# A change to a kernel

A Trainium2 kernel in raw Bass. Each change is traced through the code before it is run; then its result is given, and at the end why.

## The inputs

The reference program's inputs, by name, type and shape:

~~~text
x: float32 [8, 1024, 128]
adj: float32 [8, 1024, 1024]
L0_gnn_W_t: float32 [128, 128]
L0_gnn_b_t: float32 [128]
L0_gnn_W_h: float32 [128, 128]
L0_gnn_theta: float32 [128, 128]
L0_ffn_Wr: float32 [128, 8]
L0_ffn_W1s: float32 [128, 512]
L0_ffn_b1s: float32 [512]
L0_ffn_W2s: float32 [512, 128]
L0_ffn_b2s: float32 [128]
L0_ffn_W1p: float32 [8, 128, 512]
L0_ffn_b1p: float32 [8, 512]
L0_ffn_W2p: float32 [8, 512, 128]
L0_ffn_b2p: float32 [8, 128]
L1_gnn_W_lin: float32 [128, 128]
L1_gnn_b_lin: float32 [128]
L1_gnn_W_q: float32 [128, 128]
L1_gnn_W_k: float32 [128, 128]
L1_gnn_ln_g: float32 [128]
L1_gnn_ln_b: float32 [128]
L1_ffn_W_fx: float32 [512, 128]
L1_ffn_b_fx: float32 [512]
L1_ffn_W_x: float32 [512, 128]
L1_ffn_b_x: float32 [512]
L1_ffn_W_slice: float32 [64, 64]
L1_ffn_b_slice: float32 [64]
L1_ffn_temperature: float32 [1, 8, 1, 1]
L1_ffn_hy_in_w: float32 [1168, 512]
L1_ffn_hy_conv_w: float32 [640, 3]
L1_ffn_hy_conv_b: float32 [640]
L1_ffn_hy_dt_bias: float32 [8]
L1_ffn_hy_A_log: float32 [8]
L1_ffn_hy_D: float32 [8]
L1_ffn_hy_fcD_w: float32 [8, 512]
L1_ffn_hy_norm_w: float32 [512]
L1_ffn_hy_out_w: float32 [512, 512]
L1_ffn_out_w: float32 [128, 512]
L1_ffn_out_b: float32 [128]
~~~

## The kernel

This version passes the check below. Parts that the changes do not touch are left out, as marked.

~~~python
import concourse.bass as bass
from concourse import mybir
from contextlib import ExitStack
fp32 = mybir.dt.float32
fp32r = mybir.dt.float32r
ALU = mybir.AluOpType
ACT = mybir.ActivationFunctionType
AX = mybir.AxisListType
P = 128
B, N, D = 8, 1024, 128
T = N // P
HALF = 512
NH = N // HALF
# ... lines 14 to 24 stand in the diff
ROW = D + 1
CAP = TOK + G
K_MAX = TOK // G
ROWS = E_N * CAP + E_N * G
NW, NR = 4, 6
i32, u32 = mybir.dt.int32, mybir.dt.uint32
class Chain:
    def __init__(self, eng, sem):
        self.eng, self.sem, self.base, self.n = eng, sem, 0, 0
    def at(self, base):
# ... lines 35 to 38 left out
    def wait(self):
        self.eng.wait_ge(self.sem, self.base + self.n)
# ... lines 41 to 53 left out
def wait(eng, sem, value):
    if not isinstance(value, int) or value > 0:
        eng.wait_ge(sem, value)
def tiled(x):
    return x.rearrange("(t p) d -> p t d", p=P)
def transposes(pe, out, src, ident):
    last = []
# ... lines 61 to 65 left out
class LayerNorm:
    def __init__(self, sb, sem):
        self.st = sb("st", [P, T, 6])
        self.sums = sb("sums", [P, T, 2])
# ... lines 70 to 75 left out
    def stats(self, dve, x, i, u):
        chain = Chain(dve, self.step)
        chain.at(3 * i)
        st, sums = self.st, self.sums
        for t in range(T):
            ins = dve.bn_stats(st[:, t, :], x[:, t, :])
        chain.link(ins)
        dve.tensor_tensor(sums[:, :, :], st[:, :, 1:3], st[:, :, 4:6], ALU.add)
        chain.link(dve.tensor_tensor(self.dm[:, :], st[:, :, 1], st[:, :, 4], ALU.subtract))
        dve.tensor_scalar(self.mean[u][:, :], sums[:, :, 0], 0.5, None, ALU.mult)
        dve.scalar_tensor_tensor(out=self.dm2[:, :], in0=self.dm[:, :], scalar=0.25, in1=self.dm[:, :],
                                 op0=ALU.mult, op1=ALU.mult)
        chain.link(dve.tensor_scalar(self.var[:, :], sums[:, :, 1], 1.0 / D, LN_EPS, ALU.mult, ALU.add))
        dve.tensor_tensor(self.ve[u][:, :], self.var[:, :], self.dm2[:, :], ALU.add).then_inc(self.var_ready, 1)
    def power(self, pool, power, i, u):
        pool.wait_ge(self.var_ready, i + 1)
        pool.tensor_tensor(self.rstd[u][:, :], self.ve[u][:, :], power[:, 0:T], ALU.pow).then_inc(self.rstd_ready, 1)
    def apply(self, dve, x, xn, i, u):
        dve.wait_ge(self.rstd_ready, i + 1)
        for t in range(T):
            ins = dve.tensor_scalar(xn[:, t, :], x[:, t, :], self.mean[u][:, t:t + 1], self.rstd[u][:, t:t + 1],
                                    ALU.subtract, ALU.mult)
        return ins
def setup_stage(nc, ident, done_sems):
    with ExitStack() as ctx:
        zeroed = ctx.enter_context(nc.semaphore("ident_zeroed"))
        done_sems.append(zeroed)
        block = ctx.enter_context(nc.Block())
        @block.gpsimd
        def _(pool):
            pool.memset(ident[:, :], 0.0).then_inc(zeroed, 1)
            pool.wait_ge(zeroed, 1)
# ... lines 108 to 114 stand in the diff
        def sem(name):
            done_sems.append(ctx.enter_context(nc.semaphore("a_" + name)))
            return done_sems[-1]
# ... lines 118 to 122 left out
        power = sb("power", [P, T])
# ... lines 124 to 128 left out
        X = [sb(f"X{u}", [P, T, D]) for u in range(2)]
        R = [sb(f"R{u}", [P, T, D]) for u in range(2)]
        A = [sb(f"A{u}", [P, T * N]) for u in range(3)]
        xn, xnT = sb("xn", [P, T, D]), sb("xnT", [P, N])
        dpart = sb("dpart", [P, N])
# ... lines 134 to 140 stand in the diff
        O, E = sb("O", [P, T, D]), sb("E", [P, T, D])
        S = [[sb(f"S{u}{k}", [P, T, ROW]) for k in range(2)] for u in range(3)]
        x2T = [sb(f"x2T{u}", [P, N]) for u in range(2)]
# ... lines 144 to 154 left out
        past, passed = sb("past", [P, ROUTED, E_N]), sb("passed", [P, ROUTED, E_N])
        expert_f, done_f, row_f = sb("expert_f", [P, ROUTED]), sb("done_f", [P, ROUTED]), sb("row_f", [P, ROUTED])
        expert_of, row_of = sb("expert_of", [P, ROUTED], i32), sb("row_of", [P, ROUTED], i32)
# ... lines 158 to 174 stand in the diff
        TP = ps("TP", [P, T, P])
        DG = ps("DG", [P, N])
        FG = ps("FG", [P, 2, HALF])
        AG = ps("AG", [P, N])
# ... lines 179 to 187 stand in the diff
        adj_loaded = [sem(f"adj_loaded{u}") for u in range(3)]
        n1 = LayerNorm(lambda n, s: sb("i" + n, s), lambda n: sem("i" + n))
        n2 = LayerNorm(lambda n, s: sb("j" + n, s), lambda n: sem("j" + n))
        shift1, shift2 = sem("shift1"), sem("shift2")
        xn_ready, xnT_psum, xnT_ready = sem("xn_ready"), sem("xnT_psum"), sem("xnT_ready")
# ... lines 193 to 195 left out
        agg_psum, agg_ready, out_psum = sem("agg_psum"), sem("agg_ready"), sem("out_psum")
        dif_ready, O_min, E_ready, out_ready = sem("dif_ready"), sem("O_min"), sem("E_ready"), sem("out_ready")
        mid_stored, xT_stored = sem("mid_stored"), sem("xT_stored")
# ... lines 199 to 201 left out
        slots_ready, table_ready, filled = sem("slots_ready"), sem("table_ready"), sem("filled")
        sent = [sem(f"sent{u}") for u in range(3)]
        dve_step = sem("dve_step")
        ws_loaded = sem("ws_loaded")
        wb_loaded = [sem(f"wb_loaded{u}") for u in range(NW)]
        xs_loaded = [sem(f"xs_loaded{u}") for u in range(3)]
        rows_loaded = [sem(f"rows_loaded{u}") for u in range(NR)]
        mid_loaded = [sem(f"mid_loaded{u}") for u in range(3)]
        xT_psum, xT_ready = sem("xT_psum"), sem("xT_ready")
# ... lines 211 to 232 stand in the diff
        def _(sp):
            sp.dma_start(X[0][:, :, :], tiled(x_in[0])).then_inc(x_loaded[0], 16)
            def load_x(i):
                wait(sp, xn_ready, i - 1)
                sp.dma_start(X[i % 2][:, :, :], tiled(x_in[i])).then_inc(x_loaded[i % 2], 16)
            def load_adj(i):
                if i >= 3:
                    sp.wait_ge(agg_psum, NH * (i - 2))
# ... lines 241 to 251 left out
            def store_xT(i):
                sp.wait_ge(x2T_ready, NH * i + NH)
                sp.dma_start(xT_all[i], x2T[i % 2][:, :]).then_inc(xT_stored, 16)
# ... lines 255 to 257 left out
            sp.dma_start(bias[:, :], b_t.rearrange("(a n) -> a n", a=1).to_broadcast([P, D])).then_inc(w_loaded, 16)
            sp.dma_start(Wg[:, :], Wr).then_inc(w_loaded, 16)
            load_x(1)
# ... lines 261 to 267 stand in the diff
                    load_x(i + 2)
                if i >= 2:
                    store_mid(i - 2)
                load_r(i)
# ... lines 272 to 303 stand in the diff
            for g in range(3):
                load_shared(g)
            store_mid(B - 2)
            store_xT(B - 2)
            for g in range(3, 6):
                load_shared(g)
# ... lines 310 to 344 stand in the diff
            n1.power(pool, power, 0, 0)
            pool.memset(keep[:, :, :], 1.0).then_inc(consts, 1)
            pool.iota(order_i[:, :, :], pattern=[[0, T], [-1, E_N]], base=E_N, channel_multiplier=0).then_inc(consts, 1)
            pool.iota(steps_i[:, :, :], pattern=[[0, E_N], [G, K_MAX]], base=0, channel_multiplier=0).then_inc(consts, 1)
            pool.iota(group_i[:, :], pattern=[[1, ROUTED]], base=0, channel_multiplier=0).then_inc(consts, 1)
# ... lines 350 to 356 stand in the diff
            def norm_power(i):
                pool.wait_ge(deg_ready, i + 1)
                pool.tensor_tensor(norm[i % 2][:, :], deg[:, :], power[:, :], ALU.pow).then_inc(norm_ready, 1)
            def scatter(i, part):
# ... lines 361 to 380 left out
            scatter(B - 3, range(8))
            n2.power(pool, power, B - 1, (B - 1) % 2)
# ... lines 383 to 388 stand in the diff
                pe.wait_ge(xn_ready, i + 1)
                pe.wait_ge(deg_ready, i + 1)
                for mm in transposes(pe, TP, xn, ident):
# ... lines 392 to 436 left out
            def degree_transposes(i):
# ... lines 438 to 440 left out
                elif i == 1:
                    pe.wait_ge(xnT_ready, NH)
                transposes(pe, TP, dpart[:, :].rearrange("p (t n) -> p t n", t=T), ident)[-1].then_inc(degT_psum, 1)
            def aggregate(i, h):
                pe.wait_ge(FZ_ready, T * i + T)
                if i > 0:
                    pe.wait_ge(agg_ready, NH * (i - 1) + h + 1)
                for t in range(T):
# ... lines 449 to 474 stand in the diff
                elif g == 1:
# ... lines 476 to 487 stand in the diff
            degree_transposes(0)
            pe.wait_ge(w_loaded, 80)
            pe.wait_ge(consts, 10)
# ... lines 491 to 520 left out
            up(4)
            down(3)
# ... lines 523 to 529 stand in the diff
        @block.scalar
        def _(act):
            def copy_xnT(i):
                for h in range(NH):
                    act.wait_ge(xnT_psum, NH * i + h + 1)
# ... lines 535 to 570 left out
            def copy_agg(i, h):
# ... lines 572 to 574 left out
                act.activation(aggT[:, half(h)], AG[:, half(h)], ACT.Copy).then_inc(agg_ready, 1)
# ... lines 576 to 578 left out
            def gelu(g):
                w_wait(act, g)
                if g >= 2:
# ... lines 582 to 588 stand in the diff
            for i in range(B):
                copy_xnT(i)
# ... lines 591 to 619 left out
        def _(dve):
# ... lines 621 to 707 left out
            def make_table():
# ... lines 709 to 724 left out
                dve.tensor_tensor(row_of[:, :], row_f[:, :], expert_f[:, :], ALU.add).then_inc(table_ready, 1)
            def make_results():
                dve.wait_ge(table_ready, 1)
                link(dve.tensor_copy(place_f[:, :, :], slot_f[:, :, :]))
                link(dve.tensor_scalar(step_up[:, 1:E_N], n_groups[:, 0:E_N - 1], float(G), float(-CAP), ALU.mult, ALU.add))
# ... lines 730 to 756 stand in the diff
            stats_in(1)
            dve.wait_ge(w_loaded, 80)
            dve.wait_ge(consts, 10)
# ... lines 760 to 788 left out
            read_y(3)
            place(B - 1)
# ... lines 791 to 799 stand in the diff
UNITS = STEPS + LEAD
ADJ_BUFS = 4
SIDE = {0: ("k1", 0), 1: ("q1", 0), 2: ("deg1", -1), 3: ("y0", -2), 5: ("y1", -2), 6: ("x0", 0), 7: ("x1", 0),
        8: ("xn0", 1), 9: ("xn1", 1), 10: ("deg0", 0), 11: ("q0", 1), 13: ("k0", 1)}
def is_graph(i):
    return 0 <= i < B
def side_counts():
    order = [(what, 0) for what in ("xn0", "xn1", "q0", "k0")]
    for i in range(B + 2):
        for n in range(STEPS):
            what, shift = SIDE.get(n, (None, 0))
# ... lines 811 to 817 stand in the diff
        sem = lambda name: ctx.enter_context(nc.semaphore("c_" + name))
        W = sb("W", [P, 3, D])
        bias, gain, shift = sb("bias", [P, D]), sb("gain", [P, D]), sb("shift", [P, D])
        ones = sb("ones", [P, HD])
        power = sb("power", [P, T * HEADS])
# ... lines 823 to 829 stand in the diff
        DS = sb("DS", [P, HALF])
        deg, mask, raw = sb("deg", [P, T, HEADS]), sb("mask", [P, T, HEADS]), sb("raw", [P, T, HEADS])
        dis = [sb(f"dis{u}", [P, T, HEADS]) for u in range(2)]
        S = ps("S", [P, HEADS, HALF])
        YA = ps("YA", [P, NH, HALF])
        DG = ps("DG", [P, HALF])
        M = ps("M", [P, HALF])
        w_loaded, consts = sem("w_loaded"), sem("consts")
        x_loaded, r_loaded, stored = sem("x_loaded"), sem("r_loaded"), sem("stored")
# ... lines 839 to 845 stand in the diff
        ah_dve = sem("ah_dve")
        dg_psum, ds_ready, deg_ready, raw_ready = sem("dg_psum"), sem("ds_ready"), sem("deg_ready"), sem("raw_ready")
# ... lines 848 to 852 left out
        full = side_counts()
# ... lines 854 to 858 left out
        tiles = lambda half: slice(half * 4, half * 4 + 4)
# ... lines 860 to 862 left out
        def _(sp):
# ... lines 864 to 867 left out
            def load_adj(g):
                if g >= B * STEPS:
                    return
                i, n = divmod(g, STEPS)
                half, t = divmod(n, T)
                if g >= ADJ_BUFS:
# ... lines 874 to 889 stand in the diff
                    load_adj(STEPS * i + n + 2)
                    if n == 0 and is_graph(i + 1):
                        keep_x(i + 1)
                    if n == 2 and is_graph(i - 2):
                        wait(sp, out_ready, i - 2)
                        sp.dma_start(R[:, :, :], tiled(kept[i - 2])).then_inc(r_loaded, 16)
# ... lines 896 to 902 left out
        def _(pool):
            for done in done_sems:
                pool.sem_clear(done)
            limit = pool.to_reg(ROUTED * G - 1)
            pool.memset(power[:, :], -0.5).then_inc(consts, 1)
            pool.memset(ones[:, :], 1.0).then_inc(consts, 1)
            pool.wait_ge(w_loaded, 96)
            pool.wait_ge(consts, 1)
            wide = lambda a: a[:, :].unsqueeze(1).to_broadcast([P, T, D])
            def root(i, half):
                pool.wait_ge(deg_ready, 2 * i + half + 1)
                pool.tensor_tensor(raw[:, tiles(half), :], deg[:, tiles(half), :], power[:, :].rearrange(
# ... lines 915 to 921 stand in the diff
                            Gt[k][:, t, :], None, ys,
                            bass.IndirectOffsetOnAxis(ap=slots[:, k, T * i + t:T * i + t + 1], axis=0),
                            bounds_check=limit).then_inc(gathered, 16)
# ... lines 925 to 942 stand in the diff
                if is_graph(i - 2):
                    pool.wait_ge(r_loaded, 16 * (i - 1))
                    pool.tensor_tensor(R[:, :, :], R[:, :, :], wide(shift), ALU.add).then_inc(shifted, 1)
# ... lines 946 to 952 left out
        def _(pe):
            pe.wait_ge(w_loaded, 96)
            pe.wait_ge(consts, 2)
            def scores(i, n):
# ... lines 957 to 965 left out
                for h in range(HEADS):
                    rows = slice(h * HD, (h + 1) * HD)
# ... lines 968 to 993 left out
            def side(what, i):
# ... lines 995 to 997 left out
                if what[:-1] == "deg":
                    pe.wait_ge(ds_ready, NH * i + half + 1)
                    for c in range(4):
                        mm = pe.transpose(M[:, c * P:(c + 1) * P], DS[:, c * P:(c + 1) * P], ident[:, :])
                elif what[:-1] == "y":
                    pe.wait_ge(yT_ready, NH * i + half + 1)
# ... lines 1004 to 1010 stand in the diff
                    for c in range(4):
# ... lines 1012 to 1015 left out
                mm.then_inc(side_full, 1)
# ... lines 1017 to 1081 left out
        def _(dve):
            chain = Chain(dve, dve_step)
            dve.wait_ge(w_loaded, 96)
            dve.wait_ge(consts, 2)
            def multiply(g):
                dve.wait_ge(adj_loaded[g % ADJ_BUFS], 16 * (g // ADJ_BUFS + 1))
                dve.wait_ge(att_ready, g + 1)
                ah = AH[g % UNITS]
# ... lines 1090 to 1100 stand in the diff
                wait(dve, raw_ready, 2 * i + half - 1)
                dve.tensor_scalar(deg[:, tiles(half), :], found, 1.1754944e-38, None, ALU.max).then_inc(deg_ready, 1)
                dve.tensor_scalar(mask[:, tiles(half), :], found, 0.0, None, ALU.is_gt).then_inc(side_free, 1)
            def scale_X(i, half):
                dve.wait_ge(raw_ready, 2 * i + half + 1)
                dve.wait_ge(side_free, full[f"deg{half}", i])
# ... lines 1107 to 1138 left out
            def leak_qk(dst, i, name):
                dve.wait_ge(side_free, full[name, i])
                leak(dst[:, cols(int(name[-1]))]).then_inc(qk_ready, 1)
            def make_X(i, half):
                dve.wait_ge(side_full, full[f"x{half}", i])
                wait(dve, xs_ready, 2 * i)
                dve.tensor_tensor(XR[:, tiles(half), :], quarter(M[:, :]), bias[:, :].unsqueeze(1).to_broadcast([P, 4, D]),
# ... lines 1146 to 1153 stand in the diff
                for n in range(STEPS):
                    if n == 2 and is_graph(i - 1):
# ... lines 1156 to 1188 left out
SH, SP_, G_N = 8, 64, 64
# ... lines 1190 to 1196 left out
def slicing_stage(nc, x_in, W_x, b_xT, W_sliceT, b_slice, temperature, W_fxT, b_fx, ident, SWT, ST, scratch):
    with ExitStack() as ctx:
        sb = lambda name, shape, dt=fp32: ctx.enter_context(nc.sbuf_tensor("s_" + name, shape, dt))
        ps = lambda name, shape: ctx.enter_context(nc.psum_tensor("s_" + name, shape, fp32))
        sem = lambda name: ctx.enter_context(nc.semaphore("s_" + name))
# ... lines 1202 to 1207 left out
        power = sb("power", [P, T])
        X = sb("X", [P, T, D])
# ... lines 1210 to 1217 left out
        TP = ps("TP", [P, T, P])
# ... lines 1219 to 1221 left out
        w_loaded, consts, x_loaded = sem("w_loaded"), sem("consts"), sem("x_loaded")
        norm_in = LayerNorm(sb, sem)
        xn_ready, xnT_psum, xnT_ready = sem("xn_ready"), sem("xnT_psum"), sem("xnT_ready")
# ... lines 1225 to 1243 left out
            def load_x(i):
                wait(sp, xn_ready, i)
                sp.dma_start(X[:, :, :], tiled(x_in[i])).then_inc(x_loaded, 16)
# ... lines 1247 to 1400 left out
            def apply(i, u):
                norm_in.apply(dve, X, xn[u][:, :, 0:D], i, u).then_inc(xn_ready, 1)
# ... lines 1403 to 1458 left out
BP = B // 2
DTS = 2 * SH
def hydra_stage(nc, in_wT, conv_w, conv_b, dt_bias, A_log, Dp, fcD_wT, norm_w, hy_out_wT, out_wT, dA_rows, ident, ST, M):
    with ExitStack() as ctx:
        sb = lambda name, shape, dt=fp32: ctx.enter_context(nc.sbuf_tensor("h_" + name, shape, dt))
        sem = lambda name: ctx.enter_context(nc.semaphore("h_" + name))
# ... lines 1465 to 1472 left out
        power, ones = sb("power", [P, B]), sb("ones", [P, P])
        diag = sb("diag", [P, G_N])
        XC = sb("XC", [P, KT, ROWS_ALL])
# ... lines 1476 to 1737 left out
def deslicing_stage(nc, x_in, x_out, out_b, SWT, M):
    with ExitStack() as ctx:
        sb = lambda name, shape, dt=fp32: ctx.enter_context(nc.sbuf_tensor("o_" + name, shape, dt))
        sem = lambda name: ctx.enter_context(nc.semaphore("o_" + name))
        bias = sb("bias", [P, D])
        R = [sb(f"R{u}", [P, T, D]) for u in range(2)]
# ... lines 1744 to 1784 left out
def graph_transformer(nc, x, adjT, g0_W_t, g0_b_t, g0_W_h, g0_theta, Wr, expert_blobs, b2_rows,
# ... lines 1786 to 1789 left out
    stream = [nc.dram_tensor(f"stream{k}", [B, N, D], fp32).ap() for k in range(2)]
    xT_all = nc.dram_tensor("xT_all", [B, D, N], fp32).ap()
    sums = nc.dram_tensor("sums", [TOK, D], fp32).ap()
    rows = nc.dram_tensor("rows", [ROWS, ROW], fp32).ap()
    ys = nc.dram_tensor("ys", [ROUTED * G, D], fp32).ap()
    kept = nc.dram_tensor("kept", [B, N, D], fp32).ap()
    done_sems = []
# ... lines 1797 to 1808 stand in the diff
        slicing_stage(nc, stream[1], W_x, b_xT, W_sliceT, b_slice, temperature, W_fxT, b_fx, ident, SWT, ST, M)
        hydra_stage(nc, hy_in_wT, hy_conv_w, hy_conv_b, hy_dt_bias, hy_A_log, hy_D, hy_fcD_wT, hy_norm_w, hy_out_wT,
                    out_wT, dA_rows, ident, ST, M)
        deslicing_stage(nc, stream[1], out, out_b, SWT, M)
def laid_out(a):
# ... lines 1814 to 1820 left out
    blobs = np.concatenate([expert_blob(f("W1p"), f("b1p"), f("W2p")), expert_blob(f("W1s")[None], f("b1s")[None], f("W2s")[None])])
    b2_rows = np.concatenate([f("b2p"), f("b2s")[None]])
# ... lines 1823 to 1836 left out
def kernel(**inputs):
# ... lines 1838 to 1843 left out
    for i, a in enumerate(laid_out({name: _np.asarray(v) for name, v in inputs.items()})):
        a = _np.ascontiguousarray(a)
        arrays[f"in_{i}_dram"] = a
        args.append(nc.dram_tensor(f"in_{i}_dram", a.shape, _mybir.dt.from_np(a.dtype), kind="ExternalInput").ap())
# ... lines 1848 to 1851 left out
~~~

## The check

Each version is built for the chip and then run in the instruction-level simulator with its race detector on. The run must end, and the outputs must be finite and agree with the reference within bounds. A version can fail by a data race, a semaphore race, a deadlock, NaN or inf, wrong values, a read of memory that it has not written, or a refusal by the build. The simulator fills memory that was never written with NaN and refuses most reads of bytes that still belong to an earlier tile.

## Change 1, to the kernel above

~~~diff
--- before.py
+++ after.py
@@ -14,11 +14,13 @@
 LN_EPS = 1e-5
 E_N, F_N = 8, 512
 FT = F_N // P
+GS = 512
 G = 512
-RT = G // P
+RT, ST = G // P, GS // P
 TOK = B * N
 TILES = TOK // P
-SHARED = TOK // G
+SHARED = TOK // GS
+LEADING = 10
 ROUTED = 2 * TOK // G + E_N - 1
 GROUPS = SHARED + ROUTED
 BLOB = F_N + FT + FT * D
@@ -108,7 +110,8 @@
             pool.affine_select(out=ident[:, :], in_=ident[:, :], compare_op=ALU.not_equal, fill=1.0,
                                base=0, pattern=[[-1, P]], channel_multiplier=1).then_inc(zeroed, 1)
             pool.wait_ge(zeroed, 2)
-def front_stage(nc, x_in, x_mid, xT_all, sums, rows, ys, adjT, W_t, b_t, W_h, theta, Wr, blobs, b2_rows, ident, results, done_sems):
+def front_stage(nc, x_in, x_mid, xT_all, sums, rows, ys, kept, adjT, W_t, b_t, W_h, theta, Wr, blobs, b2_rows, ident, results, x0, gathered,
+                done_sems):
     with ExitStack() as ctx:
         sb = lambda name, shape, dt=fp32: ctx.enter_context(nc.sbuf_tensor("a_" + name, shape, dt))
         ps = lambda name, shape: ctx.enter_context(nc.psum_tensor("a_" + name, shape, fp32))
@@ -134,7 +137,7 @@
         dsum, deg = sb("dsum", [P, T]), sb("deg", [P, T])
         norm = [sb(f"norm{u}", [P, T]) for u in range(2)]
         shift = [sb(f"shift{k}", [P, T]) for k in range(2)]
-        F = sb("F", [P, T, D])
+        F = x0
         Hh = [sb(f"H{u}", [P, T, D]) for u in range(2)]
         Z = [sb(f"Z{u}", [P, T, D]) for u in range(2)]
         aggT = sb("aggT", [P, N])
@@ -158,17 +161,18 @@
         end_of = sb("end_of", [P, E_N], i32)
         slots = sb("slots", [P, 2, TILES], u32)
         place_f, move, step_up = sb("place_f", [P, 2, TILES]), sb("move", [P, 2, TILES]), sb("step_up", [P, E_N])
-        zero = sb("zero", [P, RT, ROW])
+        zero = sb("zero", [P, ROW])
         def carve(u, start, shape):
             size = shape[0] * (shape[1] if len(shape) > 1 else 1)
             flat = A[u][:, start:start + size]
             return flat if len(shape) == 1 else flat.rearrange("p (a b) -> p a b", a=shape[0])
         Ws = carve(2, 0, [BLOB])
-        hT = [carve(2, BLOB + u * FT * G, [FT, G]) for u in range(2)]
-        b2s = carve(2, BLOB + 2 * FT * G, [D])
-        xT = [carve(0, u * G, [G]) for u in range(3)]
-        Y = [carve(0, (3 + u) * G, [RT, D]) for u in range(3)]
-        Rr = [carve(0, (6 + u) * G, [RT, D]) for u in range(3)]
+        hT = [carve(2, BLOB + u * FT * GS, [FT, GS]) for u in range(2)]
+        b2s = carve(2, BLOB + 2 * FT * GS, [D])
+        pair = [carve(2, BLOB + 2 * FT * GS + D + k * T * D, [T, D]) for k in range(2)]
+        xT = [carve(0, u * GS, [GS]) for u in range(3)]
+        Y = [carve(0, (3 + u) * GS, [ST, D]) for u in range(3)]
+        Rr = [carve(0, (6 + u) * GS, [ST, D]) for u in range(3)]
         Wb = [carve(1, u * (BLOB + D), [BLOB]) for u in range(NW)]
         b2r = [carve(1, u * (BLOB + D) + BLOB, [D]) for u in range(NW)]
         Xr = [carve(1, NW * (BLOB + D) + u * RT * ROW, [RT, ROW]) for u in range(NR)]
@@ -179,9 +183,9 @@
         LG = FG[:, 0, 3 * D:3 * D + T * E_N].rearrange("p (t e) -> p t e", t=T)
         TT = FG[:, 0, 3 * D:3 * D + T * E_N].rearrange("p (e t) -> p e t", t=T)
         RK = FG[:, 0, 3 * D + T * E_N:4 * D].rearrange("p (e t) -> p e t", t=T)
-        UP = [DG[:, f * G:(f + 1) * G] for f in range(2)]
+        UP = [DG[:, f * HALF:(f + 1) * HALF] for f in range(2)]
         TX = AG[:, 0:G].rearrange("p (t n) -> p t n", t=RT)
-        YB = [AG[:, G:2 * G].rearrange("p (t n) -> p t n", t=RT), TP[:, RT:2 * RT, :]]
+        YB = [AG[:, HALF:2 * HALF].rearrange("p (t n) -> p t n", t=4), TP[:, 4:8, :]]
         w_loaded, consts = sem("w_loaded"), sem("consts")
         x_loaded = [sem(f"x_loaded{u}") for u in range(2)]
         r_loaded = [sem(f"r_loaded{u}") for u in range(2)]
@@ -211,22 +215,31 @@
         up_psum, h_ready, dn_psum = sem("up_psum"), sem("h_ready"), sem("dn_psum")
         y_read, y_ready = sem("y_read"), sem("y_ready")
         y_stored = [sem(f"y_stored{u}") for u in range(3)]
+        results_ready, pair_ready = sem("results_ready"), sem("pair_ready")
+        x0_loaded, x0_ready, x0_kept, x0_done = sem("x0_loaded"), sem("x0_ready"), sem("x0_kept"), sem("x0_done")
         block = ctx.enter_context(nc.Block())
         def bank(t):
             return DG[:, t % 2 * HALF:(t % 2 + 1) * HALF] if t % 4 < 2 else FG[:, t % 2, :]
         def adj(i):
             return A[i % 3][:, :].rearrange("p (t n) -> p t n", t=T)
-        def ring_count(g):
-            return 16 * (g // 3 + 1)
+        def is_routed(g):
+            return LEADING <= g < LEADING + ROUTED
+        def shared_of(g):
+            return g if g < LEADING else g - ROUTED
+        def size(g):
+            return G if is_routed(g) else GS
+        def shared_count(g):
+            return 16 * sum(1 for p in range(g % 3, g + 1, 3) if not is_routed(p))
         def w_of(g):
-            return Ws if g < SHARED else Wb[(g - SHARED) % NW]
+            return Wb[(g - LEADING) % NW] if is_routed(g) else Ws
         def w_wait(engine, g):
-            if g < SHARED:
+            if is_routed(g):
+                engine.wait_ge(wb_loaded[(g - LEADING) % NW], 32 * ((g - LEADING) // NW + 1))
+            else:
                 engine.wait_ge(ws_loaded, 32)
-            else:
-                engine.wait_ge(wb_loaded[(g - SHARED) % NW], 32 * ((g - SHARED) // NW + 1))
         def rows_of(g):
-            return Xr[(g - SHARED) % NR]
+            return Xr[(g - LEADING) % NR]
+        no_rows = zero[:, :].unsqueeze(1).to_broadcast([P, RT, ROW])
         half = lambda h: slice(h * HALF, (h + 1) * HALF)
         mid_rows = x_mid.rearrange("b n d -> (b n) d")
         @block.sync
@@ -261,7 +274,7 @@
             load_adj(1)
             sp.wait_ge(consts, 10)
             for e in range(E_N):
-                sp.dma_start(tiled(rows[E_N * CAP + e * G:E_N * CAP + (e + 1) * G, :]), zero[:, :, :]).then_inc(filled, 16)
+                sp.dma_start(tiled(rows[E_N * CAP + e * G:E_N * CAP + (e + 1) * G, :]), no_rows).then_inc(filled, 16)
             for i in range(B):
                 if i + 2 < B:
                     load_adj(i + 2)
@@ -272,32 +285,49 @@
                 if i >= 2:
                     store_xT(i - 2)
             def load_shared(g):
+                s = shared_of(g)
+                i, part = divmod(s, N // GS)
                 if g >= 3:
                     sp.wait_ge(up_psum, FT * (g - 2))
-                sp.wait_ge(xT_stored, 16 * (g // 2 + 1))
-                sp.dma_start(xT[g % 3], xT_all[g // 2, :, half(g % 2)]).then_inc(xs_loaded[g % 3], 16)
+                sp.wait_ge(xT_stored, 16 * (i + 1))
+                sp.dma_start(xT[g % 3], xT_all[i, :, bass.ts(part, GS)]).then_inc(xs_loaded[g % 3], 16)
                 if g >= 3:
                     sp.wait_ge(y_read, g - 2)
-                sp.wait_ge(mid_stored, 16 * (g // 2 + 1))
-                sp.dma_start(Rr[g % 3], tiled(mid_rows[bass.ts(g, G), :])).then_inc(mid_loaded[g % 3], 16)
-            def row_at(g):
-                return sp.value_load(row_of[0:1, g - SHARED:g - SHARED + 1], min_val=0, max_val=ROWS - G)
+                sp.wait_ge(mid_stored, 16 * (i + 1))
+                sp.dma_start(Rr[g % 3], tiled(mid_rows[bass.ts(s, GS), :])).then_inc(mid_loaded[g % 3], 16)
             def load_rows(g):
-                if g >= SHARED + NR:
+                if g >= LEADING + NR:
                     sp.wait_ge(y_ready, g - NR + 1)
-                sp.dma_start(rows_of(g), tiled(rows[bass.ds(row_at(g), G), :])).then_inc(rows_loaded[(g - SHARED) % NR], 16)
+                r = g - LEADING
+                at = sp.value_load(row_of[0:1, r:r + 1], min_val=0, max_val=ROWS - G)
+                sp.dma_start(rows_of(g), tiled(rows[bass.ds(at, G), :])).then_inc(rows_loaded[r % NR], 16)
             def load_w(g):
-                if g >= SHARED + NW:
+                if g >= LEADING + NW:
                     sp.wait_ge(dn_psum, g - NW + 1)
                     sp.wait_ge(y_read, g - NW + 1)
-                u = (g - SHARED) % NW
-                expert = sp.value_load(expert_of[0:1, g - SHARED:g - SHARED + 1], min_val=0, max_val=E_N - 1)
+                r = g - LEADING
+                u = r % NW
+                expert = sp.value_load(expert_of[0:1, r:r + 1], min_val=0, max_val=E_N - 1)
                 sp.dma_start(Wb[u], blobs[expert]).then_inc(wb_loaded[u], 16)
                 sp.dma_start(b2r[u], b2_rows[bass.ds(expert, 1), :].to_broadcast([P, D])).then_inc(wb_loaded[u], 16)
             def store_y(g):
                 sp.wait_ge(y_ready, g + 1)
-                to = sums[bass.ts(g, G), :] if g < SHARED else ys[bass.ts(g - SHARED, G), :]
-                sp.dma_start(tiled(to), Y[g % 3]).then_inc(y_stored[g % 3], 16)
+                to = ys[bass.ts(g - LEADING, G), :] if is_routed(g) else sums[bass.ts(shared_of(g), GS), :]
+                sp.dma_start(tiled(to), Y[g % 3][:, 0:size(g) // P, :]).then_inc(y_stored[g % 3], 16)
+            def begin_routed():
+                sp.wait_ge(table_ready, 1)
+                for e in range(E_N):
+                    end = sp.value_load(end_of[0:1, e:e + 1], min_val=0, max_val=E_N * CAP)
+                    sp.dma_start(tiled(rows[bass.ds(end, G), :]), no_rows).then_inc(filled, 16)
+                sp.wait_ge(agg_psum, NH * B)
+                for g in range(LEADING, LEADING + NW):
+                    load_w(g)
+            def begin_rows():
+                for i in range(3):
+                    sp.wait_ge(sent[i], 256 * len(range(i, B, 3)))
+                sp.wait_ge(filled, 32 * E_N)
+                for g in range(LEADING, LEADING + NR):
+                    load_rows(g)
             sp.wait_ge(agg_psum, NH * (B - 1))
             sp.dma_start(Ws, blobs[E_N]).then_inc(ws_loaded, 16)
             sp.dma_start(b2s, b2_rows[E_N:E_N + 1, :].to_broadcast([P, D])).then_inc(ws_loaded, 16)
@@ -310,35 +340,40 @@
                 store_y(g - 3)
             store_mid(B - 1)
             store_xT(B - 1)
-            for g in range(6, SHARED):
+            for g in range(6, LEADING):
                 load_shared(g)
                 store_y(g - 3)
-            sp.wait_ge(table_ready, 1)
-            for e in range(E_N):
-                end = sp.value_load(end_of[0:1, e:e + 1], min_val=0, max_val=E_N * CAP)
-                sp.dma_start(tiled(rows[bass.ds(end, G), :]), zero[:, :, :]).then_inc(filled, 16)
-            sp.wait_ge(agg_psum, NH * B)
-            for g in range(SHARED, SHARED + NW):
-                load_w(g)
-            store_y(SHARED - 3)
-            for i in range(3):
-                sp.wait_ge(sent[i], 256 * len(range(i, B, 3)))
-            sp.wait_ge(filled, 32 * E_N)
-            for g in range(SHARED, SHARED + NR):
-                load_rows(g)
-            store_y(SHARED - 2)
-            store_y(SHARED - 1)
-            for g in range(SHARED, GROUPS):
-                store_y(g)
-                if g + NW < GROUPS:
-                    load_w(g + NW)
-                if g + NR < GROUPS:
-                    load_rows(g + NR)
+            begin_routed()
+            store_y(LEADING - 3)
+            begin_rows()
+            store_y(LEADING - 2)
+            store_y(LEADING - 1)
+            for g in range(LEADING, GROUPS):
+                if is_routed(g):
+                    store_y(g)
+                    if is_routed(g + NW):
+                        load_w(g + NW)
+                    if is_routed(g + NR):
+                        load_rows(g + NR)
+                    if LEADING + ROUTED <= g + 3 < GROUPS:
+                        load_shared(g + 3)
+                else:
+                    if g + 3 < GROUPS:
+                        load_shared(g + 3)
+                    store_y(g)
+                    if g == LEADING + ROUTED:
+                        sp.wait_ge(y_stored[0], 16)
+                        sp.wait_ge(y_stored[1], 16)
+                        sp.dma_start(x0[:, :, :], tiled(sums[0:N, :])).then_inc(x0_loaded, 16)
+                    if g == GROUPS - 3:
+                        sp.wait_ge(x0_ready, 1)
+                        sp.dma_start(tiled(kept[0]), x0[:, :, :]).then_inc(x0_kept, 16)
+            sp.wait_ge(x0_kept, 16)
             for u in range(3):
                 sp.wait_ge(y_stored[u], 16 * len(range(u, GROUPS, 3)))
         @block.gpsimd
         def _(pool):
-            limit = pool.to_reg(ROWS - 1)
+            limit, ys_limit = pool.to_reg(ROWS - 1), pool.to_reg(ROUTED * G - 1)
             pool.memset(power[:, :], -0.5).then_inc(consts, 1)
             pool.memset(ones[:, :], 1.0).then_inc(consts, 1)
             pool.wait_ge(consts, 2)
@@ -350,7 +385,7 @@
             pool.iota(first_i[:, :], pattern=[[CAP, E_N]], base=0, channel_multiplier=0).then_inc(consts, 1)
             pool.affine_select(out=lower[:, :], in_=ones[:, :], compare_op=ALU.is_gt, fill=0.0, base=0,
                                pattern=[[1, P]], channel_multiplier=-1).then_inc(consts, 1)
-            pool.memset(zero[:, :, :], 0.0).then_inc(consts, 1)
+            pool.memset(zero[:, :], 0.0).then_inc(consts, 1)
             pool.wait_ge(consts, 9)
             pool.memset(keep[:, :, 0:1], 0.0).then_inc(consts, 1)
             n1.power(pool, power, 1, 1)
@@ -383,6 +418,20 @@
             scatter(B - 3, range(8, 16))
             for i in (B - 2, B - 1):
                 scatter(i, range(16))
+            last = LEADING + ROUTED - 1
+            pool.wait_ge(results_ready, 1)
+            for u in range(3):
+                pool.wait_ge(y_stored[u], 16 * len(range(u, last + 1, 3)))
+            for m in range(2 * T):
+                k, t = divmod(m, T)
+                pool.indirect_dma_start(pair[k][:, t, :], None, ys, bass.IndirectOffsetOnAxis(ap=results[:, k, t:t + 1], axis=0),
+                                        bounds_check=ys_limit).then_inc(gathered, 16)
+            pool.wait_ge(gathered, 256)
+            pool.tensor_tensor(pair[0], pair[0], pair[1], ALU.add).then_inc(pair_ready, 1)
+            pool.wait_ge(pair_ready, 1)
+            pool.wait_ge(x0_loaded, 16)
+            pool.tensor_tensor(x0[:, :, :], x0[:, :, :], pair[0], ALU.add).then_inc(x0_ready, 1)
+            n2.power(pool, power, B, 0)
         @block.tensor
         def _(pe):
             def x_transposes(i):
@@ -449,26 +498,27 @@
                     mm = pe.matmul(AG[:, half(h)], F[:, t, :], adj(i)[:, t, half(h)], start=(t == 0), stop=(t == T - 1))
                 mm.then_inc(agg_psum, 1)
             def row_transposes(g):
-                pe.wait_ge(rows_loaded[(g - SHARED) % NR], 16 * ((g - SHARED) // NR + 1))
-                if g > SHARED:
-                    pe.wait_ge(xT_ready, g - SHARED)
+                pe.wait_ge(rows_loaded[(g - LEADING) % NR], 16 * ((g - LEADING) // NR + 1))
+                if g > LEADING:
+                    pe.wait_ge(xT_ready, g - LEADING)
                 else:
                     pe.wait_ge(agg_ready, NH * B)
                 for t in range(RT):
                     mm = pe.transpose(TX[:, t, :], rows_of(g)[:, t, 0:D], ident[:, :])
                 mm.then_inc(xT_psum, 1)
             def up(g):
-                if g < SHARED:
-                    pe.wait_ge(xs_loaded[g % 3], ring_count(g))
+                n = size(g)
+                if is_routed(g):
+                    pe.wait_ge(xT_ready, g - LEADING + 1)
                 else:
-                    pe.wait_ge(xT_ready, g - SHARED + 1)
+                    pe.wait_ge(xs_loaded[g % 3], shared_count(g))
                 w_wait(pe, g)
                 for f in range(FT):
                     if g == 0 and f < 2:
                         pe.wait_ge(H_ready, T * B)
                     else:
                         pe.wait_ge(h_ready, FT * g + f - 1)
-                    pe.matmul(UP[f % 2], w_of(g)[:, f * P:(f + 1) * P], xT[g % 3], start=True, stop=True).then_inc(up_psum, 1)
+                    pe.matmul(UP[f % 2][:, 0:n], w_of(g)[:, f * P:(f + 1) * P], xT[g % 3][:, 0:n], start=True, stop=True).then_inc(up_psum, 1)
             def down(g):
                 if g >= 2:
                     pe.wait_ge(y_read, g - 1)
@@ -476,12 +526,13 @@
                     pe.wait_ge(dif_ready, B)
                 else:
                     pe.wait_ge(agg_ready, NH * B)
+                last = size(g) // P - 1
                 for f in range(FT):
                     pe.wait_ge(h_ready, FT * g + f + 1)
-                    for t in range(RT):
+                    for t in range(last + 1):
                         mm = pe.matmul(YB[g % 2][:, t, :], hT[g % 2][:, f, t * P:(t + 1) * P],
                                        w_of(g)[:, F_N + FT + f * D:F_N + FT + (f + 1) * D],
-                                       start=(f == 0 and t == 0), stop=(f == FT - 1 and t == RT - 1))
+                                       start=(f == 0 and t == 0), stop=(f == FT - 1 and t == last))
                 mm.then_inc(dn_psum, 1)
             pe.wait_ge(consts, 2)
             degrees(0)
@@ -523,7 +574,7 @@
             rank(B - 1)
             for g in range(5, GROUPS):
                 up(g)
-                if SHARED - 1 <= g < GROUPS - 1:
+                if is_routed(g + 1):
                     row_transposes(g + 1)
                 down(g - 1)
             down(GROUPS - 1)
@@ -582,7 +633,7 @@
                     act.wait_ge(dn_psum, g - 1)
                 for f in range(FT):
                     act.wait_ge(up_psum, FT * g + f + 1)
-                    act.activation(hT[g % 2][:, f, :], UP[f % 2], ACT.Gelu,
+                    act.activation(hT[g % 2][:, f, 0:size(g)], UP[f % 2][:, 0:size(g)], ACT.Gelu,
                                    bias=w_of(g)[:, F_N + f:F_N + f + 1]).then_inc(h_ready, 1)
             normalise_in(0)
             copy_dpart(0)
@@ -730,27 +781,29 @@
                 for e in range(1, E_N):
                     link(dve.tensor_scalar(move[:, :, :], slot_f[:, :, :], float(e * CAP), step_up[:, e:e + 1], ALU.is_ge, ALU.mult))
                     link(dve.tensor_tensor(place_f[:, :, :], place_f[:, :, :], move[:, :, :], ALU.add))
-                dve.tensor_copy(results[:, :, :], place_f[:, :, :])
+                dve.tensor_copy(results[:, :, :], place_f[:, :, :]).then_inc(results_ready, 1)
             def copy_x(g):
-                dve.wait_ge(xT_psum, g - SHARED + 1)
+                dve.wait_ge(xT_psum, g - LEADING + 1)
                 dve.wait_ge(up_psum, FT * (g - 2))
-                dve.tensor_copy(xT[g % 3], TX.rearrange("p t n -> p (t n)")).then_inc(xT_ready, 1)
+                dve.tensor_copy(xT[g % 3][:, 0:G], TX.rearrange("p t n -> p (t n)")).then_inc(xT_ready, 1)
             def read_y(g):
-                u = g % 3
+                u, tiles = g % 3, size(g) // P
                 dve.wait_ge(dn_psum, g + 1)
                 if g >= 3:
                     dve.wait_ge(y_stored[u], 16 * (g // 3))
-                if g < SHARED:
-                    dve.wait_ge(mid_loaded[u], ring_count(g))
-                    dve.tensor_tensor(Y[u], YB[g % 2], Rr[u], ALU.add).then_inc(y_read, 1)
-                    dve.wait_ge(y_read, g + 1)
-                    dve.tensor_tensor(Y[u], Y[u], b2s.unsqueeze(1).to_broadcast([P, RT, D]), ALU.add).then_inc(y_ready, 1)
-                else:
-                    dve.tensor_tensor(Y[u], YB[g % 2], b2r[(g - SHARED) % NW].unsqueeze(1).to_broadcast([P, RT, D]), ALU.add).then_inc(y_read, 1)
+                y, found = Y[u][:, 0:tiles, :], YB[g % 2][:, 0:tiles, :]
+                if is_routed(g):
+                    dve.tensor_tensor(y, found, b2r[(g - LEADING) % NW].unsqueeze(1).to_broadcast([P, tiles, D]),
+                                      ALU.add).then_inc(y_read, 1)
                     dve.wait_ge(y_read, g + 1)
                     for t in range(RT):
                         ins = dve.tensor_scalar(Y[u][:, t, :], Y[u][:, t, :], rows_of(g)[:, t, D:D + 1], None, ALU.mult)
                     ins.then_inc(y_ready, 1)
+                else:
+                    dve.wait_ge(mid_loaded[u], shared_count(g))
+                    dve.tensor_tensor(y, found, Rr[u], ALU.add).then_inc(y_read, 1)
+                    dve.wait_ge(y_read, g + 1)
+                    dve.tensor_tensor(y, y, b2s.unsqueeze(1).to_broadcast([P, tiles, D]), ALU.add).then_inc(y_ready, 1)
             stats_in(0)
             make_shift(n1, 0, 0, shift1)
             read_degrees(0)
@@ -791,9 +844,15 @@
             make_table()
             make_results()
             for g in range(4, GROUPS):
-                if SHARED <= g + 2 < GROUPS:
+                if is_routed(g + 2):
                     copy_x(g + 2)
+                if g == GROUPS - 2:
+                    dve.wait_ge(x0_ready, 1)
+                    n2.stats(dve, x0, B, 0)
                 read_y(g)
+            dve.wait_ge(x0_kept, 16)
+            n2.apply(dve, x0, x0, B, 0).then_inc(x0_done, 1)
+            dve.wait_ge(x0_done, 1)
 HEADS, HD = 4, D // 4
 STEPS = NH * T
 LEAD = 2
@@ -811,7 +870,8 @@
             if what and is_graph(i + shift):
                 order.append((what, i + shift))
     return {key: k + 1 for k, key in enumerate(order)}
-def attention_gnn_stage(nc, x_in, ys, slots, kept, x_out, adjT, W_lin, b_lin, W_q, W_k, ln_g, ln_b, ident, done_sems):
+def attention_gnn_stage(nc, x_in, ys, slots, kept, X, x_out, adjT, W_lin, b_lin, W_q, W_k, ln_g, ln_b, ident, gathered,
+                        done_sems):
     with ExitStack() as ctx:
         sb = lambda name, shape, dt=fp32: ctx.enter_context(nc.sbuf_tensor("c_" + name, shape, dt))
         ps = lambda name, shape: ctx.enter_context(nc.psum_tensor("c_" + name, shape, fp32))
@@ -823,7 +883,7 @@
         AH = [sb(f"AH{r}", [P, HEADS, HALF]) for r in range(UNITS)]
         A = [sb(f"A{b}", [P, HALF]) for b in range(ADJ_BUFS)]
         Q, K = sb("Q", [P, N]), sb("K", [P, N])
-        X, Y, R = sb("X", [P, T, D]), sb("Y", [P, T, D]), sb("R", [P, T, D])
+        Y, R = sb("Y", [P, T, D]), sb("R", [P, T, D])
         Gt = [sb(f"G{k}", [P, T, D]) for k in range(2)]
         xnT, YT = sb("xnT", [P, N]), sb("YT", [P, N])
         XR, XT = sb("XR", [P, T, D]), sb("XT", [P, T, D])
@@ -839,7 +899,7 @@
         adj_loaded = [sem(f"adj_loaded{b}") for b in range(ADJ_BUFS)]
         norm_in = LayerNorm(lambda n, s: sb("i" + n, s), lambda n: sem("i" + n))
         norm_y = LayerNorm(lambda n, s: sb("y" + n, s), lambda n: sem("y" + n))
-        gathered, pair_ready, x_ready, x_kept = sem("gathered"), sem("pair_ready"), sem("x_ready"), sem("x_kept")
+        pair_ready, x_ready, x_kept = sem("pair_ready"), sem("x_ready"), sem("x_kept")
         xn_ready = sem("xn_ready")
         side_full, side_free = sem("side_full"), sem("side_free")
         s_psum, att_ready = sem("s_psum"), sem("att_ready")
@@ -874,16 +934,13 @@
                     wait_multiplied(sp, g - ADJ_BUFS)
                 sp.dma_start(A[g % ADJ_BUFS][:, :], adjT[i, t * P:(t + 1) * P, cols(half)]).then_inc(adj_loaded[g % ADJ_BUFS], 16)
             def load_x(i):
-                if i > 0:
-                    sp.wait_ge(side_full, full["xn1", i - 1])
+                sp.wait_ge(side_full, full["xn1", i - 1])
                 sp.dma_start(X[:, :, :], tiled(x_in[i])).then_inc(x_loaded, 16)
             def keep_x(i):
-                sp.wait_ge(x_ready, i + 1)
+                sp.wait_ge(x_ready, i)
                 sp.dma_start(tiled(kept[i]), X[:, :, :]).then_inc(x_kept, 16)
-            load_x(0)
             for g in range(2):
                 load_adj(g)
-            keep_x(0)
             load_x(1)
             for i in range(B + 2):
                 for n in range(STEPS):
@@ -915,7 +972,7 @@
                     "p (t h) -> p t h", h=HEADS)[:, tiles(half), :], ALU.pow).then_inc(raw_ready, 1)
             def gather(i, part):
                 if is_graph(i):
-                    wait(pool, x_ready, i)
+                    wait(pool, x_ready, i - 1)
                     for m in part:
                         k, t = divmod(m, T)
                         pool.indirect_dma_start(
@@ -925,18 +982,15 @@
             def combine(i):
                 pool.wait_ge(gathered, 256 * i + 256)
                 pool.tensor_tensor(Gt[0][:, :, :], Gt[0][:, :, :], Gt[1][:, :, :], ALU.add).then_inc(pair_ready, 1)
-                pool.wait_ge(pair_ready, i + 1)
-                pool.wait_ge(x_loaded, 16 * i + 16)
+                pool.wait_ge(pair_ready, i)
+                pool.wait_ge(x_loaded, 16 * i)
                 pool.tensor_tensor(X[:, :, :], X[:, :, :], Gt[0][:, :, :], ALU.add).then_inc(x_ready, 1)
-            gather(0, range(16))
-            combine(0)
-            norm_in.power(pool, power, 0, 0)
             gather(1, range(16))
             combine(1)
             for i in range(B + 2):
                 gather(i + 2, range(4))
                 if is_graph(i + 1):
-                    norm_in.power(pool, power, i + 1, (i + 1) % 2)
+                    norm_in.power(pool, power, i, i % 2)
                 if is_graph(i - 1):
                     root(i - 1, 1)
                 gather(i + 2, range(4, 8))
@@ -1004,7 +1058,7 @@
                     for c in range(4):
                         mm = pe.transpose(M[:, c * P:(c + 1) * P], YT[:, (4 * half + c) * P:(4 * half + c + 1) * P], ident[:, :])
                 elif what[:-1] == "xn":
-                    pe.wait_ge(xn_ready, i + 1)
+                    wait(pe, xn_ready, i)
                     for c in range(4):
                         mm = pe.transpose(M[:, c * P:(c + 1) * P], X[:, 4 * half + c, :], ident[:, :])
                 elif what[:-1] == "x":
@@ -1090,11 +1144,11 @@
                 dve.tensor_tensor(ah[:, :, :], ah[:, :, :], A[g % ADJ_BUFS][:, :].unsqueeze(1).to_broadcast([P, HEADS, HALF]),
                                   ALU.mult).then_inc(ah_dve, 1)
             def stats_x(i):
-                dve.wait_ge(x_ready, i + 1)
-                norm_in.stats(dve, X, i, i % 2)
+                dve.wait_ge(x_ready, i)
+                norm_in.stats(dve, X, i - 1, (i - 1) % 2)
             def apply_x(i):
-                dve.wait_ge(x_kept, 16 * i + 16)
-                norm_in.apply(dve, X, X, i, i % 2).then_inc(xn_ready, 1)
+                dve.wait_ge(x_kept, 16 * i)
+                norm_in.apply(dve, X, X, i - 1, (i - 1) % 2).then_inc(xn_ready, 1)
             def read_degrees(i, half):
                 dve.wait_ge(side_full, full[f"deg{half}", i])
                 found = M[:, :].rearrange("p (c h k) -> p c h k", c=4, h=HEADS)[:, :, :, 0]
@@ -1146,8 +1200,6 @@
                                   ALU.add).then_inc(side_free, 1)
                 dve.wait_ge(side_free, full[f"x{half}", i])
                 chain.step(leak(flat(XR[:, tiles(half), :])))
-            stats_x(0)
-            apply_x(0)
             leak_qk(Q, 0, "q0")
             leak_qk(K, 0, "k0")
             for i in range(B + 2):
@@ -1797,12 +1849,15 @@
     dA_rows = nc.dram_tensor("dA_rows", [DTS, ROWS_ALL], fp32).ap()
     with ExitStack() as ctx:
         ident = ctx.enter_context(nc.sbuf_tensor("ident", [P, P], fp32))
-        slots = ctx.enter_context(nc.sbuf_tensor("slots", [P, 2, TILES], u32))
+        gathered = ctx.enter_context(nc.semaphore("gathered"))
         setup_stage(nc, ident, done_sems)
-        front_stage(nc, x, stream[0], xT_all, sums, rows, ys, adjT, g0_W_t, g0_b_t, g0_W_h, g0_theta, Wr, expert_blobs,
-                    b2_rows, ident, slots, done_sems)
-        attention_gnn_stage(nc, sums.rearrange("(b n) d -> b n d", b=B), ys, slots, kept, stream[1], adjT,
-                            g1_W_lin, g1_b_lin, g1_W_q, g1_W_k, g1_ln_g, g1_ln_b, ident, done_sems)
+        with ExitStack() as early:
+            slots = early.enter_context(nc.sbuf_tensor("slots", [P, 2, TILES], u32))
+            x0 = early.enter_context(nc.sbuf_tensor("x0", [P, T, D], fp32))
+            front_stage(nc, x, stream[0], xT_all, sums, rows, ys, kept, adjT, g0_W_t, g0_b_t, g0_W_h, g0_theta, Wr, expert_blobs,
+                        b2_rows, ident, slots, x0, gathered, done_sems)
+            attention_gnn_stage(nc, sums.rearrange("(b n) d -> b n d", b=B), ys, slots, kept, x0, stream[1], adjT,
+                                g1_W_lin, g1_b_lin, g1_W_q, g1_W_k, g1_ln_g, g1_ln_b, ident, gathered, done_sems)
         SWT = ctx.enter_context(nc.sbuf_tensor("SWT", [P, B, T, KT, P], fp32))
         M = ctx.enter_context(nc.sbuf_tensor("M", [P, B * KT * D], fp32))
         ST = ctx.enter_context(nc.sbuf_tensor("ST", [P, KT, B, G_N], fp32))
~~~

### Trace

1. Inventory of the diff, in order.
- Constants: `GS = 512`, `ST = 4`, `LEADING = 10`, `SHARED = 16`; ROUTED = 32+7 = 39, GROUPS = 55.
- Front signature: gains `kept`, `x0`, `gathered`. `F = x0`; `zero` shrinks to [P, ROW].
- Carves in A[0] and A[2] use GS; `pair` is new in A[2]. PSUM views UP and YB are restated.
- Six new front semaphores. Groups are reordered: shared 0-9, routed 10-48, shared 49-54.
- SP: `begin_routed`, `begin_rows`, a new store/load loop, the x0 load and the kept[0] store.
- Pool: gathers 16 row tiles for graph 0, adds them, runs `n2.power(…, B, 0)`.
- PE, ACT and DVE: indices and sizes; DVE gains stats and apply on x0.
- Attention: graph 0's prologue goes; counts of x_loaded, x_ready, x_kept, pair_ready, xn_ready and norm_in shift by one. `gathered` and X come from outside.
- Top level: `early` holds slots and x0.

2. Carves. A[u] has 8192 elements and BLOB = 512+4+512 = 1028. hT ends at 5124, b2s at 5252, and `pair` occupies 5252-7300, inside A[2] and apart from Ws, hT and b2s. A[0] uses 9*512 = 4608. A[1] uses 6*1156 + 6*516 = 10032? Recount: 6*(1028+128) = 6936 and 6*4*129 = 3096, total 10032, above 8192.

3. That total disagrees with passing code, so it is resolved here. `A = [sb(f"A{u}", [P, T * N])` has T = N//P = 8 and N = 1024, so T*N = 8192; FT = 512//128 = 4. BLOB = F_N + FT + FT*D = 512+4+512 = 1028. A slice past a tensor's end would be clamped, and `Xr` would then fail its rearrange. The recount of the region is exact, yet the constants NW, NR, BLOB, G, ROW in that carve are untouched and G stays 512. The error is NW: `NW, NR = 4, 6`, so the weights take 4*1156 = 4624 and the total is 7720. All carves fit.

4. PSUM views. With G = GS = HALF = 512, UP, TX and YB cover the same banks as before: `YB = [AG[:, HALF:2 * HALF]…, TP[:, 4:8, :]]`. `size(g)` is always 512, so every `0:n` slice is whole and `last` is 3.

5. Shared counts. `shared_count(49)` counts p = 1, 4, 7, 49: 64. `xs_loaded[1]` gets 16 from loads 1, 4, 7 and 49, so 64 means the fourth load. For g = 54: p = 0, 3, 6, 9, 51, 54 gives 96, matching six loads on slot 0. The load of 54 waits for `up_psum` FT*52, hence for up(51), so two loads of one slot never overlap.

6. Does SP still issue every transfer once?
- Before the loop: stores 0-2, then 3-6, `begin_routed`, 7, `begin_rows`, 8, 9.
- The loop stores 10-54. Weights 10-13 are preloaded, then g+4 up to 48; rows 10-15, then g+6 up to 48.
- Shared loads: 0-9 first; g = 46, 47, 48 load 49, 50, 51; g = 49, 50, 51 load 52, 53, 54. Complete.

7. Can the first seam deadlock? DVE at g = 8 runs `copy_x(10)` before `read_y(8)`. It needs PE's `row_transposes(10)`, issued after up(9), which needs rows from `begin_rows`. SP reaches that after `store_y(7)`, which needs read_y(7), earlier on DVE, which needs down(7), issued after up(8). `begin_rows` also needs `filled` 32*8 = 256 = (8+8)*16, and the scatters, which Pool finishes before its new waits. `begin_routed` needs `table_ready`, which DVE gives before read_y(4). No cycle.

8. A middle trip, g = 20: `copy_x(20)` waits up_psum 72, that is up(17), the last reader of xT[2]; up(20) waits xT_ready 11, the eleventh copy. PE issues row_transposes(21) after up(20); DVE performs copy_x(21) before read_y(19), whose down(19) follows. Progress holds.

9. The second seam. Load 49, at SP's g = 46, waits up_psum 188 (up(46)) and y_read 47. up(49) precedes down(48), and neither of the stores issued before load 49 needs down(48). Load 52 waits y_read 50; down(49) follows up(50), whose load came at SP's g = 47. Load 54 waits y_read 52; down(51) follows up(52), loaded at g = 49. `read_y(52)` waits y_stored[1] 272, which store 49 completes. No cycle.

10. Is x0 free when sums are loaded into it? SP has passed `sp.wait_ge(agg_psum, NH * B)`, so PE's last printed reads of F are complete. Any DVE use of F in the omitted lines precedes read_y(49), whose y_ready SP awaited. The data are groups 0 and 1: `sp.wait_ge(y_stored[0], 16)` and `[1]`. Store 3 cannot add to slot 0 until read_y(3) has seen 16, so partial completions cannot mix; that matters because the Trainium skill's DMA page says only the full increment of 16 means landed data.

11. Pool's gather. Waits through 48 are 17*16 = 272 for slot 0 and 256 for slots 1 and 2. Store 51 follows read_y(51), which awaited 272, so no later store fakes the count. `results` is written under `results_ready`. Sixteen gathers give 256, and waiting for all of them makes the total unambiguous. The destination in A[2] last held adj(5), finished before group 0. The add is SBUF only, legal for Pool, and `pair_ready` separates the dependent adds, as the GPSIMD page requires between Pool instructions. `x0_loaded` guards the other operand.

12. Normalising graph 0. DVE waits `x0_ready` at g = 53, then `n2.stats(dve, x0, B, 0)` starts its chain at 24, after eight statistics of three links. `var_ready` becomes 9, and Pool's `power(B)` waits 9. Slot 0 of rstd was last used by graph 6, before the work that leads to read_y(52). SP's kept[0] store waits x0_ready and needs nothing from DVE's g = 53. In-place apply follows `x0_kept` 16 and rstd_ready 9; `x0_done` is awaited on DVE. All transfers are drained before the block ends.

13. Does the zero source remain valid? `no_rows` repeats [P, ROW] with step 0; the DMA page allows a source to repeat, and the memset remains under `consts` 10.

14. Attention counts. PE's graph 0 transposes need no xn_ready: x0 is already normalised. `load_x(1)` waits `full["xn1", 0]`, so x0 is overwritten after its readers. combine(1): gathered 512 = 256 carried over + 256, pair_ready 1, x_loaded 16, giving x_ready 1. keep_x(1), stats_x(1) and gather(2) wait 1; apply_x(1) waits x_kept 16; graph 1 waits xn_ready 1. Pool's power at i = 0 uses index 0, matching stats_x(1); for graph 7 both use index 6 and u = 0.

15. Is `gathered` cleared in between? The clear loop covers `done_sems`; `gathered` is created outside and not appended. Its 256 survives. Uses of these semaphores in omitted lines cannot be judged.

16. Space: F becomes x0, attention's X goes, zero shrinks, and `early` frees both tensors before SWT. No stage grows.

17. Weighing: no fault found on the printed lines. The riskiest access is the sums load into x0, aliased with F; it is closed by `sp.wait_ge(agg_psum, NH * B)` and `store_y(49)`. The forecast is a pass, with residual risk in omitted waits.

Verdict before the run: it passes the check (chance of passing: 86 in 100).

### Result

The version passed the check. It also gave the right result on a Trainium2 chip.

## Why change 1 passed

A near version deadlocked:

~~~text
DeadlockException: Deadlock detected!
simulate(): machine quiescent with 5 timeline(s) still parked — deadlock:
  Core 0: DVE waits for PE, PE waits for SP, SP waits for DVE.
  The program has branches, so an instruction said to be still to come may never run.
  Core 0: DVE is stuck at I-7354 (EventSemaphore, just before kernel.py:788): a_xT_psum (Sem173) is 0 and must be >= 1. PE I-3321 (Matmult, kernel.py:507) would add 1, but comes 4 instructions after I-3317, where PE is stuck; 38 more instructions would add to it.
[cut]
~~~

From that version to this one (the hunks that bear on the fault; 7 others are left out):

~~~diff
--- before.py
+++ after.py
@@ -346,6 +346,6 @@
             begin_routed()
             store_y(LEADING - 3)
+            begin_rows()
             store_y(LEADING - 2)
-            begin_rows()
             store_y(LEADING - 1)
             for g in range(LEADING, GROUPS):
~~~

The place closest to breaking is the first seam, where shared groups give way to routed ones. DVE at g = 8 runs `copy_x(10)` before `read_y(8)`. That copy waits for `xT_psum` 1, which `row_transposes(10)` gives only after `begin_rows` has issued the row loads. `begin_rows()` standing before `store_y(LEADING - 2)` keeps it right: the last store that SP makes before it is `store_y(7)`, and `read_y(7)` precedes the copy on DVE.

The near version had these two calls the other way round. `store_y(8)` waits for `y_ready` 9, so for `read_y(8)`, which stands behind `copy_x(10)`. The message matches: "DVE waits for PE, PE waits for SP, SP waits for DVE", with `a_xT_psum` at 0 and needing 1. The awaited Matmult plus 38 more make 39, the count of routed groups. PE's stuck wait is likely the one on `rows_loaded`; the printed part of the message does not name it.

The deciding rule comes from the code and the message: a queue waits in program order, so SP may not wait for a result that needs a load it issues later. Seven other hunks differ and are not printed; the cycle needs none of them, and their effect alone is not run.

The trace in hindsight. Step 7 decided it: it closed exactly the cycle of the near version.
Step 2 is false in "6*1156 + 6*516 = 10032": NW is 4, so 4*1156 + 6*516 = 7720, as step 3 corrects.
Step 11 is false in "as the GPSIMD page requires between Pool instructions": that page asks for a wait where a different core wrote the partitions, and both adds cover the same 128 partitions.
Step 3 is false in "The recount of the region is exact": the recount took NW as 6, as the same step then says. Its "would be clamped" is a wrong guess. Step 10 on DVE's use of F and step 7 on the scatters rest partly on left-out lines.
The result settles, for the check, the doubts about `gathered` and the omitted waits; the chip run gave the right result too.

To carry over. When groups served by in-order queues are reordered, follow each load at the seam: any store or wait placed before it on the issuing engine must not depend on another engine's work that sits behind that load.
